# A change to a kernel

A Trainium2 kernel in raw Bass. Each change is traced through the code before it is run; then its result is given, and at the end why.

## The inputs

From the reference program:

~~~python
kernel_name = 'mk_seq_preln_d1_jaxref_r4_5e5b03'
~~~

The reference program's inputs, by name, type and shape:

~~~text
L0_attn_hidden_states: float32 [2, 2048, 256]
L0_attn_Wq: float32 [256, 256]
L0_attn_bq: float32 [256]
L0_attn_Wk: float32 [256, 256]
L0_attn_bk: float32 [256]
L0_attn_Wv: float32 [256, 256]
L0_attn_bv: float32 [256]
L0_attn_Wo: float32 [768, 256]
L0_attn_bo: float32 [256]
L0_attn_Wg: float32 [256, 3]
L0_attn_bg: float32 [3]
L0_attn_Wc: float32 [1024, 256]
L0_attn_bc: float32 [256]
L0_attn_Ws: float32 [256, 1]
L0_attn_bs: float32 [1]
L0_ffn_ln1_w: float32 [256]
L0_ffn_ln2_w: float32 [256]
L0_ffn_wqkv: float32 [384, 256]
L0_ffn_wo: float32 [256, 256]
L0_ffn_gate_w: float32 [8, 256]
L0_ffn_w13: float32 [8, 1024, 256]
L0_ffn_w2: float32 [8, 256, 512]
~~~

## The kernel

This version passes the check below. Parts that the changes do not touch are left out, as marked.

~~~python
from contextlib import ExitStack
import concourse.bass as bass
import numpy as np
from concourse import mybir
F32 = mybir.dt.float32
BF16 = mybir.dt.bfloat16
I32 = mybir.dt.int32
U32 = mybir.dt.uint32
ALU = mybir.AluOpType
ACT = mybir.ActivationFunctionType
AX = mybir.AxisListType
P = 128
B, L, H = 2, 2048, 256
C = H // P
T = B * L // P
TB = L // P
# ... lines 17 to 22 left out
NH, NKV, HD = 16, 4, 16
GRP = NH // NKV
# ... lines 25 to 27 left out
NEG = -1e30
# ... lines 29 to 31 left out
class Chain:
    def __init__(self, eng, sem, base=0):
        self.eng, self.sem, self.base, self.k = eng, sem, base, 0
    def at(self, base):
        self.base, self.k = base, 0
    def link(self, ins, apart=False):
        self.k += 1
        ins.then_inc(self.sem, 1)
        if apart:
            wait_apart(self.eng, self.sem, self.base + self.k)
        else:
            self.eng.wait_ge(self.sem, self.base + self.k)
# ... lines 44 to 47 left out
def build(nc, x, Wq, bq, Wk, bk, Wv, bv, Wo, bo, Wg, bg, Wc, bc, Ws, bs,
          ln1_w, ln2_w, wqkv, wo, gate_w, w13, w2, cos_t, sin_t, out):
    with ExitStack() as whole:
        def sb(name, shape, dt=F32, ctx=whole):
            return ctx.enter_context(nc.sbuf_tensor(name, shape, dt))
        def ps(name, shape, dt=F32, ctx=whole):
# ... lines 54 to 68 left out
        with ExitStack() as layer1:
            def sb1(name, shape, dt=F32):
                return sb(name, shape, dt, layer1)
            base = sb1("base", [P, T, H])
# ... lines 73 to 82 left out
            GS = sb1("GS", [P, T, 4])
# ... lines 84 to 88 left out
def stage1(nc, layer, sb, ps, sem, env):
    v = Names(env)
    x_rows, x1, base, xnT, ident, ones, GS = v.x_rows, v.x1, v.base, v.xnT, v.ident, v.ones, v.GS
    G = 4
    with ExitStack() as ctx:
# ... lines 94 to 106 left out
        with nc.Block() as block:
# ... lines 108 to 143 left out
            def _(pool):
# ... lines 145 to 148 left out
                nc.gpsimd.affine_select(out=ident[:, :], in_=ident[:, :], compare_op=ALU.not_equal, fill=1.0,
                                        base=0, pattern=[[-1, P]], channel_multiplier=1).then_inc(const1, 1)
                pool.sem_inc(base_copied, 1)
                with pool.Fori(0, T // G) as i:
                    wait_apart(pool, stats_done, G * i + G)
                    nc.gpsimd.tensor_scalar(rstd[:, 0, :], mv[:, 0, :, 1], 1e-5, None, ALU.add).then_inc(var_eps, 1)
# ... lines 155 to 158 left out
                    nc.gpsimd.tensor_copy(base[:, bass.ds(i * G, G), :], xf[:, :, :]).then_inc(base_copied, 1)
# ... lines 160 to 207 left out
def stage23(nc, layer, sb, ps, sem, env):
    v = Names(env)
    base, xnT, ident, ones, GS = v.base, v.xnT, v.ident, v.ones, v.GS
    with ExitStack() as ctx:
# ... lines 212 to 214 left out
        with ExitStack() as c2:
# ... lines 216 to 230 left out
            with nc.Block() as block:
# ... lines 232 to 239 left out
                def _(pe):
                    nc.tensor.transpose(pS32[:, :], GS[:, :, 3], ident[:, :]).then_inc(s32_T, 1)
                    n = 0
                    def bank():
# ... lines 244 to 246 left out
                    for b in range(B):
                        for m in range(C):
                            o = bank()
# ... lines 250 to 256 left out
                    for b in range(B):
                        pe.wait_ge(proj_out, 2 * b + 2)
                        for w in (v.wq_s, v.wk_s):
                            for m in range(C):
                                o = bank()
# ... lines 262 to 266 left out
                    for b in range(B):
                        for i in range(CT):
                            o = bank()[:, 0:H]
# ... lines 270 to 301 left out
                def _(dve):
# ... lines 303 to 306 left out
                    ch.link(nc.vector.tensor_scalar(eg[:, :, :], eg[:, :, :], 1.0, None, ALU.add))
                    ch.link(nc.vector.reciprocal(eg[:, :, :], eg[:, :, :]))
                    ch.link(nc.vector.reduce_sum(gsum[:, :], eg[:, :, :], AX.X))
                    ch.link(nc.vector.tensor_scalar(gsum[:, :], gsum[:, :], 1e-6, None, ALU.add))
# ... lines 311 to 317 left out
                    with dve.Fori(0, SEL // 8) as i:
                        ch.at(2 * i + done)
                        ch.link(nc.vector.max(best[:, :], work[:, :]), apart=True)
                        ch.link(nc.vector.match_replace(work[:, :], best[:, :], work[:, :], -3e38), apart=True)
                    ch.at(done + 2 * (SEL // 8))
                    least = best[:, 7:8]
                    ch.link(nc.vector.tensor_scalar(above[:, :], srow[:, :], least, 0.0, ALU.is_gt, ALU.add,
                                                    accum_out=need[:, 0:1]))
                    ch.link(nc.vector.tensor_scalar(equal[:, :], srow[:, :], least, None, ALU.is_equal))
                    ch.link(nc.vector.tensor_scalar(need[:, 1:2], need[:, 0:1], -1.0, float(SEL), ALU.mult, ALU.add))
                    ch.link(nc.vector.tensor_tensor_scan(cum[:, :], ones_row[:, :], equal[:, :], 0.0, ALU.mult, ALU.add))
                    ch.link(nc.vector.scalar_tensor_tensor(out=equal[:, :], in0=cum[:, :], scalar=need[:, 1:2],
                                                           in1=equal[:, :], op0=ALU.is_le, op1=ALU.mult))
                    ch.link(nc.vector.tensor_tensor(above[:, :], above[:, :], equal[:, :], ALU.add))
                    ch.link(nc.vector.tensor_tensor_scan(cum[:, :], ones_row[:, :], above[:, :], 0.0, ALU.mult, ALU.add))
                    nc.vector.tensor_tensor(srow[:, :], cum[:, :], above[:, :], ALU.mult).then_inc(place_ready, 1)
                    dve.wait_ge(place_T, 1)
                    nc.vector.tensor_scalar(PC[:, :, :], pPC[:, :, :], -1.0, None, ALU.add).then_inc(place_out, 1)
                    dve.wait_ge(place_out, 1)
        with ExitStack() as c3:
# ... lines 338 to 362 left out
            with nc.Block() as block:
                @block.gpsimd
                def _(pool):
                    nc.gpsimd.iota(iota_i[:, :], pattern=[[1, P]], base=0, channel_multiplier=0).then_inc(iota_in, 1)
# ... lines 367 to 369 left out
                    for t in list(range(0, TB * B, CT)):
                        last = nc.gpsimd.tensor_tensor(base[:, t:t + CT, :], base[:, t:t + CT, :],
                                                       v.bo_b[:, :].unsqueeze(1).to_broadcast([P, CT, H]), ALU.add)
                        last.then_inc(bo_in, 1)
                @block.tensor
                def _(pe):
                    for b in range(B):
# ... lines 377 to 379 left out
                        for c in range(C):
                            for t in range(TB):
                                last = nc.tensor.matmul(pX[:, c * P:(c + 1) * P], base[:, b * TB + t, c * P:(c + 1) * P],
# ... lines 383 to 481 left out
                def _(dve):
# ... lines 483 to 487 left out
                    def tile_max(n):
                        w = tiles[n][2] * P
                        dve.wait_ge(scores, n + 1)
                        nc.vector.reduce_max(nmax[:, n % 2, 0:1], pS[:, n % 2, 0:w], AX.X).then_inc(rowmax, 1)
# ... lines 492 to 506 left out
                    def tile_add(n):
# ... lines 508 to 513 left out
                        nc.vector.tensor_tensor(base[:, t, :], base[:, t, :], pO[:, :], ALU.add).then_inc(added, 1)
# ... lines 515 to 522 left out
def stage4(nc, layer, sb, ps, sem, env):
    v = Names(env)
    base, xnT, ident, GS, x1 = v.base, v.xnT, v.ident, v.GS, v.x1
# ... lines 526 to 535 left out
    with ExitStack() as ctx:
# ... lines 537 to 558 left out
        with nc.Block() as block:
            @block.gpsimd
            def _(pool):
                nc.gpsimd.memset(block_p[:, :, :], 0.0).then_inc(s.zero4, 1)
                for t in range(T):
                    k = t % 2
                    pool.wait_ge(s.z_mv, t + 1)
                    nc.gpsimd.tensor_scalar(rstd[:, k, 0:1], mv[:, k, 1:2], 0.25, 1e-6, ALU.mult, ALU.add).then_inc(s.pow_in, 1)
# ... lines 567 to 683 left out
            def _(dve):
                def most(t):
# ... lines 686 to 688 left out
                    nc.vector.tensor_reduce(nmax[:, t % 2, :], pS[:, t % 2, 0:WIN], AX.X, ALU.max,
# ... lines 690 to 704 left out
                def finish(t):
# ... lines 706 to 710 left out
                    nc.vector.scalar_tensor_tensor(out=z[:, k, :], in0=pO[:, k, 0:H], scalar=rr[:, k, 1:2],
                                                   in1=base[:, t, :], op0=ALU.mult, op1=ALU.add).then_inc(s.z_sum, 1)
# ... lines 713 to 718 left out
                def norm(t):
# ... lines 720 to 724 left out
                    nc.vector.scalar_tensor_tensor(out=x1[:, t, :], in0=z[:, k, :], scalar=rstd[:, k, 1:2],
                                                   in1=x1[:, t, :], op0=ALU.mult, op1=ALU.add).then_inc(s.x1_out, 1)
# ... lines 727 to 754 left out
        jrow, ej, before, rowf = (sb(n, [P, NTAB], F32, late) for n in ("jrow", "ej", "before", "rowf"))
# ... lines 756 to 772 left out
def stage5(nc, sb, ps, sem, env, base_env):
# ... lines 774 to 779 left out
    with ExitStack() as ctx:
# ... lines 781 to 801 left out
        def rotate(eng, ns, side, n):
# ... lines 803 to 818 left out
            ns.tensor_tensor(o[:, :, 1, :], yc[:, :, 1, :], ys[:, :, 0, :], ALU.add).then_inc(turned[side], 1)
        with nc.Block() as block:
# ... lines 821 to 888 left out
            def _(pool):
                def root(q):
                    four = slice(G * q, G * q + G)
                    pool.wait_ge(s.mv, G * q + G)
                    nc.gpsimd.tensor_scalar(vare[:, four], mv[:, four, 1], 1.0 + 1e-5, 1e-10, ALU.mult,
                                            ALU.add).then_inc(s.vare, 1)
# ... lines 895 to 905 left out
            def _(dve):
# ... lines 907 to 915 left out
                for n in range(3):
                    nc.vector.tensor_tensor_reduce(scaled[:, n, :], raw[:, n, :], ln1_b[:, :], 1.0, 0.0, ALU.mult, ALU.add,
# ... lines 918 to 941 left out
NPART = len(PARTS_Q)
ROWS = NPART * HD
CH = L // 512
# ... lines 945 to 951 left out
BANKS = 4
# ... lines 953 to 956 left out
def background():
    items = []
    for gi in range(NG):
        for c in range(CH):
            if c % 2 == 0:
                items += [("K", gi, c // 2)] + [("Q", gi, h, c // 2) for h in range(GRP)]
            items += [("U", gi, h, qt, part) for h in range(GRP) for qt in range(4 * c, 4 * c + 4) for part in range(c + 1)]
            items.append(("M", CH * gi + c))
    for k in range(CH * NG - 1):
        at = items.index(("M", k))
        items.insert(at + 10, items.pop(at))
    return items
def unit_width(qt, part):
    return min(512, (qt + 1) * P - 512 * part)
def cost(item):
    return unit_width(item[3], item[4]) + 110 if item[0] == "U" else 300
def schedule():
    items = background()
    done, total = [], 0
    for item in items:
        total += cost(item)
        done.append(total)
    ends, now = [], 0
    for gi, c, kt in STEPS:
        now += 512 - max(0, kt - 4 * c) * P + 64
        ends.append(now)
    through = [done[items.index(("M", k))] for k in range(CH * NG)]
    points = [(0.0, through[0])]
    for k in range(1, CH * NG):
        points.append((float(ends[max(0, first_step(k) - LEAD)]), through[k]))
    hull = []
    for x, y in points:
        while hull and hull[-1][0] == x:
            hull.pop()
        while len(hull) >= 2 and (hull[-1][1] - hull[-2][1]) * (x - hull[-2][0]) <= (y - hull[-2][1]) * (hull[-1][0] - hull[-2][0]):
            hull.pop()
        hull.append((x, y))
    before = [x for x, d in zip(items, done) if d <= through[0]]
    beside, at = [], len(before)
    for x in ends:
        upto = at
        if x >= hull[-1][0]:
            level = total
        else:
            level = next(a[1] + (b[1] - a[1]) * (x - a[0]) / (b[0] - a[0]) for a, b in zip(hull, hull[1:]) if x < b[0])
        while upto < len(items) and done[upto] <= level + 1e-6:
            upto += 1
        beside.append(items[at:upto])
        at = upto
    assert at == len(items)
    return before, beside
def contexts(s):
    if s >= 1 and STEPS[s - 1][2] == 0 and s > 1:
        return [CH * STEPS[s - 2][0] + STEPS[s - 2][1]]
    return []
class Plan:
    def __init__(self):
        self.before, self.beside = schedule()
        order = list(self.before)
        for s in range(len(STEPS)):
            order += self.beside[s] + [("O", k) for k in contexts(s)]
        order.append(("O", CH * NG - 1))
        self.bank, self.clear, self.count = {}, {}, {}
        counts = {"copied": 0, "mrow_out": 0, "unit_max": 0, "o_put": 0}
        last = [None] * BANKS
        for n, item in enumerate(order):
            by = {"K": "copied", "Q": "copied", "M": "mrow_out", "U": "unit_max", "O": "o_put"}[item[0]]
            counts[by] += 1
            self.bank[item], self.clear[item], self.count[item] = n % BANKS, last[n % BANKS], counts[by]
            last[n % BANKS] = (by, counts[by])
        self.units_through = {}
        for k in range(CH * NG):
            self.units_through[k] = max(self.count[x] for x in order if x[0] == "U" and CH * x[1] + x[3] // 4 == k)
        self.last_unit = {x: CH * x[1] + x[3] // 4 for x in order
                          if x[0] == "U" and self.count[x] == self.units_through[CH * x[1] + x[3] // 4]}
def stage6(nc, sb, ps, sem, env, base_env):
    v, u = Names(env), base_env
    QKV, ident = v.QKV, u.ident
    plan = Plan()
    NS_ = len(KSTEPS)
# ... lines 1037 to 1043 stand in the diff
        rem = sb("rem", [P, 2, TB, GRP * HD], F32, ctx)
        KT = sb("KT", [P, 2, L], BF16, ctx)
        QT = sb("QT", [P, 2, GRP, L], BF16, ctx)
        VV = sb("VV", [P, 2, TB, 32], F32, ctx)
        prob = sb("prob6", [P, 3, GRP, 512], F32, ctx)
        mx = sb("mx", [P, GRP, TB, CH], F32, ctx)
        mneg = sb("mneg", [P, 2, 4, GRP], F32, ctx)
        mrem = sb("mrem", [P, 2, 4, GRP], F32, ctx)
        mpart = sb("mpart", [P, TB, GRP, 3], BF16, ctx)
        mrow = sb("mrow", [GRP * 3, L], BF16, ctx)
        oS = sb("oS", [P, 512], F32, ctx)
        den = sb("den", [P, 4, GRP], F32, ctx)
        pS = ps("pS6", [P, NSC, 512], F32, ctx)
        pO = ps("pO6", [P, 512], F32, ctx)
        pM = ps("pM6", [P, BANKS, 512], F32, ctx)
        pMb = [pM[:, k, :].bitcast(BF16) for k in range(BANKS)]
        names = ("zero", "masks", "masks_b", "kparts", "vparts", "turn_mm", "copied", "unit_mm", "unit_max", "nmax",
                 "mparts", "m_mm", "mrow_out", "head_mm", "head_exp", "pv", "o_out", "o_mm", "den_out", "o_put",
                 "vv_init", "ones_in", "qchain", "mchain", "first_chain", "first_copied")
        s = Names({n: sem("c_" + n) for n in names})
        mrow_in = [sem(f"c_mrow_in{n}") for n in range(2)]
        def split(ns, ch, copied, src, parts, slots, rests):
            for part in range(3):
                at = [n for n in range(NPART) if slots[n] == part]
                now = src if part == 0 else rests[part - 1]
                ch.link(ns.tensor_copy(parts(at[0]), now), apart=True)
                for n in at[1:]:
                    ns.tensor_copy(parts(n), parts(at[0])).then_inc(copied, 1)
                if part < 2:
                    ch.link(ns.tensor_tensor(rests[part], now, parts(at[0]), ALU.subtract), apart=True)
        def split_queries(ns, ch, copied, t0, g, room):
            q = QKV[:, t0:t0 + TB, g * GRP * HD:(g + 1) * GRP * HD].rearrange("p t (h d) -> p t h d", d=HD)
            split(ns, ch, copied, q, lambda n: Qt[:, :, :, n * HD:(n + 1) * HD], PARTS_Q,
                  [r.rearrange("p t (h d) -> p t h d", d=HD) for r in room])
        with nc.Block() as block:
            @block.sync
            def _(sp):
                sp.wait_ge(s.ones_in, 1)
                for k in range(CH * NG):
                    par, cols = (k // CH) % 2, slice(512 * (k % CH), 512 * (k % CH) + 512)
                    sp.wait_ge(s.mrow_out, k + 1)
                    if k >= 2:
                        sp.wait_ge(mrow_in[k % 2], 64 * (k // 2))
                    for h in range(GRP):
                        sp.dma_start(QT[ROWS:ROWS + 3, par, h, cols], mrow[3 * h:3 * h + 3, cols]).then_inc(mrow_in[k % 2], 16)
                for n in range(2):
# ... lines 1090 to 1105 stand in the diff
                                        pattern=[[1, P]], channel_multiplier=-1).then_inc(s.masks, 1)
                pool.wait_ge(s.masks, 2)
                nc.gpsimd.tensor_copy(mask_kq[:, :], maskf[:, :]).then_inc(s.masks_b, 1)
                pool.wait_ge(s.vv_init, 1)
                ch = Chain(pool, s.qchain)
                mch = Chain(pool, s.mchain)
                def prepare(gi):
                    t0, g = gi // NKV * TB, gi % NKV
                    if gi >= 1:
                        pool.wait_ge(s.turn_mm, 10 * gi)
                    ch.at(10 * gi)
                    k = QKV[:, t0:t0 + TB, NH * HD + g * HD:NH * HD + (g + 1) * HD]
                    split(nc.gpsimd, ch, s.kparts, k, lambda n: Kt[:, :, n * HD:(n + 1) * HD], PARTS_K,
                          [rem[:, r, :, 0:HD] for r in range(2)])
                    if gi >= 1:
                        split_queries(nc.gpsimd, ch, s.kparts, t0, g, [rem[:, r] for r in range(2)])
                        assert ch.k == 10
                def values_in(gi):
                    t0, g = gi // NKV * TB, gi % NKV
                    if gi >= 2:
                        pool.wait_ge(s.pv, NS_ * (gi - 1))
                    at = (NH + NKV) * HD + g * HD
                    nc.gpsimd.tensor_copy(VV[:, gi % 2, :, 0:HD], QKV[:, t0:t0 + TB, at:at + HD]).then_inc(s.vparts, 1)
                def maxima_parts(k):
                    tiles = slice(4 * (k % CH), 4 * (k % CH) + 4)
                    pool.wait_ge(s.nmax, k + 1)
                    if k >= CH:
                        pool.wait_ge(s.m_mm, k - CH + 1)
                    m = mneg[:, k % 2]
                    mch.link(nc.gpsimd.tensor_copy(mpart[:, tiles, :, 0], m))
                    mch.link(nc.gpsimd.tensor_tensor(mrem[:, 0], m, mpart[:, tiles, :, 0], ALU.subtract))
                    mch.link(nc.gpsimd.tensor_copy(mpart[:, tiles, :, 1], mrem[:, 0]))
                    mch.link(nc.gpsimd.tensor_tensor(mrem[:, 1], mrem[:, 0], mpart[:, tiles, :, 1], ALU.subtract))
                    nc.gpsimd.tensor_copy(mpart[:, tiles, :, 2], mrem[:, 1]).then_inc(s.mparts, 1)
                prepare(0)
                values_in(0)
                for k in range(CH * NG):
                    maxima_parts(k)
                    gi = k // CH + 1
                    if k % CH == 1 and gi < NG:
                        prepare(gi)
                    if k % CH == 3 and gi < NG:
# ... lines 1148 to 1154 stand in the diff
                        name, count = plan.clear[item]
                        pe.wait_ge(s[name], count)
                    return plan.bank[item]
                def beside(item):
                    kind = item[0]
                    bank = take(item)
                    if kind == "M":
                        k = item[1]
                        pe.wait_ge(s.mparts, k + 1)
                        for j in range(4):
                            src = mpart[:, 4 * (k % CH) + j, :, :].rearrange("p h a -> p (h a)")
                            last = nc.tensor.transpose(pMb[bank][0:3 * GRP, j * P:(j + 1) * P], src, identb[:, :])
                        last.then_inc(s.m_mm, 1)
                        return
                    gi = item[1]
                    if kind in "KQ":
                        f = item[-1]
                        if kind == "K" or gi == 0:
                            pe.wait_ge(s.qchain, 10 * gi + 5)
                            pe.wait_ge(s.kparts, 6 * gi + 3)
                        if kind == "Q":
                            pe.wait_ge(s.qchain, 10 * gi + 10)
                            pe.wait_ge(s.kparts, 6 * gi + 6)
                        for j in range(8):
                            t = 8 * f + j
                            src = Kt[:, t, :] if kind == "K" else Qt[:, t, item[2], :]
                            last = nc.tensor.transpose(pMb[bank][0:ROWS, j * P:(j + 1) * P], src, identb[:, :])
                        last.then_inc(s.turn_mm, 1)
                        return
                    _, gi, h, qt, part = item
                    par = gi % 2
                    if part == 0 and qt % 8 == 0:
# ... lines 1187 to 1195 stand in the diff
                    par = gi % 2
                    lo = max(0, kt - 4 * c) * P
                    diag = kt >= 4 * c
                    if kt == 0 and pr == 0:
                        pe.wait_ge(mrow_in[c % 2], 64 * ((CH * gi + c) // 2) + 64)
                    for hh in range(2):
                        h = 2 * pr + hh
                        p = GRP * n + h
                        if p >= NSC:
                            pe.wait_ge(s.head_exp, p - NSC + 1)
                        last = nc.tensor.matmul(pS[:, p % NSC, lo:512], KT[0:ROWS + 3, par, kt * P:(kt + 1) * P],
                                                QT[0:ROWS + 3, par, h, 512 * c + lo:512 * c + 512], start=True,
                                                stop=not diag)
                        if diag:
                            last = nc.tensor.matmul(pS[:, p % NSC, lo:lo + P], identb[:, :], mask_kq[:, :], start=False,
                                                    stop=True)
                        last.then_inc(s.head_mm, 1)
                        if hh == 0:
                            between()
                def values(n):
                    gi, c, kt = STEPS[n]
                    lo = max(0, kt - 4 * c) * P
                    pe.wait_ge(s.head_exp, GRP * n + GRP)
                    if kt == 0:
                        if n:
                            pe.wait_ge(s.o_out, CH * gi + c)
                        pe.wait_ge(s.vparts, gi + 1)
                    for h in range(GRP):
                        last = nc.tensor.matmul(pO[32 * h:32 * h + 32, lo:512], VV[:, gi % 2, kt, :],
                                                prob[:, n % 3, h, lo:512], start=(kt == 0),
                                                stop=(kt == 4 * c + 3), tile_position=(0, 32 * h))
                    last.then_inc(s.pv, 1)
                def chunk_out(k):
                    pe.wait_ge(s.o_out, k + 1)
                    bank = take(("O", k))
                    for j in range(4):
                        last = nc.tensor.transpose(pM[:, bank, j * P:(j + 1) * P], oS[:, j * P:(j + 1) * P], ident[:, :])
                    last.then_inc(s.o_mm, 1)
                for item in plan.before:
                    beside(item)
                pair(0, 0, lambda: None)
                pair(0, 1, lambda: None)
                last_step = len(STEPS) - 1
                for n in range(len(STEPS)):
                    extra = plan.beside[n]
                    def some(place):
                        for x in extra[place * len(extra) // 5:(place + 1) * len(extra) // 5]:
                            beside(x)
                    some(0)
                    if n < last_step:
                        pair(n + 1, 0, lambda: some(1))
                    else:
                        some(1)
                    some(2)
                    if n:
                        values(n - 1)
                    some(3)
                    if n < last_step:
                        pair(n + 1, 1, lambda: some(4))
                    else:
                        some(4)
                    for k in contexts(n):
                        chunk_out(k)
                values(last_step)
                chunk_out(CH * NG - 1)
            @block.scalar
            def _(act):
                act.wait_ge(s.vv_init, 1)
                def beside(item):
                    bank = plan.bank[item]
                    if item[0] in "KQ":
                        par = item[1] % 2
                        act.wait_ge(s.turn_mm, plan.count[item])
                        cols = slice(item[-1] * 1024, item[-1] * 1024 + 1024)
                        dst = KT[0:ROWS, par, cols] if item[0] == "K" else QT[0:ROWS, par, item[2], cols]
                        nc.scalar.copy(dst, pMb[bank][0:ROWS, :]).then_inc(s.copied, 1)
                    if item[0] == "M":
                        k = item[1]
                        act.wait_ge(s.m_mm, k + 1)
                        if k >= CH:
                            act.wait_ge(mrow_in[k % 2], 64 * ((k - CH) // 2) + 64)
                        cols = slice(512 * (k % CH), 512 * (k % CH) + 512)
                        nc.scalar.copy(mrow[:, cols], pMb[bank][0:3 * GRP, 0:512]).then_inc(s.mrow_out, 1)
                for item in plan.before:
                    beside(item)
                def exponential(n, h):
                    gi, c, kt = STEPS[n]
                    lo = max(0, kt - 4 * c) * P
                    p = GRP * n + h
                    if n >= 3 and h == 0:
                        act.wait_ge(s.pv, n - 2)
                    act.wait_ge(s.head_mm, p + 1)
                    nc.scalar.activation(prob[:, n % 3, h, lo:512], pS[:, p % NSC, lo:512], ACT.Exp,
                                         scale=SCALE).then_inc(s.head_exp, 1)
                for h in range(GRP):
                    exponential(0, h)
                for n in range(len(STEPS)):
                    extra = plan.beside[n]
                    for place, head in enumerate((0, 1, None, 2, 3)):
                        for x in extra[place * len(extra) // 5:(place + 1) * len(extra) // 5]:
                            beside(x)
                        if n + 1 < len(STEPS) and head is not None:
                            exponential(n + 1, head)
            @block.vector
            def _(dve):
                nc.vector.memset(KT[ROWS:ROWS + 3, :, :], 1.0).then_inc(s.ones_in, 1)
                first = Chain(dve, s.first_chain)
                spare = prob[:, 0:2, :, :].rearrange("p r a n -> p r (a n)")
                split_queries(nc.vector, first, s.first_copied, 0, 0,
                              [spare[:, r, 0:TB * GRP * HD].rearrange("p (t n) -> p t n", t=TB) for r in range(2)])
                dve.wait_ge(s.first_copied, 3)
                dve.wait_ge(s.qchain, 5)
                dve.wait_ge(s.kparts, 3)
                dve.sem_inc(s.qchain, 5)
                dve.sem_inc(s.kparts, 3)
                def beside(item):
                    if item[0] != "U":
# ... lines 1313 to 1320 stand in the diff
                        dve.wait_ge(s.unit_max, plan.count[item])
                        if k >= 2:
                            dve.wait_ge(s.mparts, k - 1)
                        nc.vector.tensor_reduce(mneg[:, k % 2].rearrange("p t h -> p h t"),
                                                mx[:, :, 4 * c:4 * c + 4, 0:c + 1], AX.X, ALU.max,
                                                negate=True).then_inc(s.nmax, 1)
                def chunk(k, n):
                    dve.wait_ge(s.pv, n)
                    if k:
                        dve.wait_ge(s.o_mm, k)
                    nc.vector.tensor_copy(oS[:, :], pO[:, :]).then_inc(s.o_out, 1)
                def chunk_put(k):
                    gi, c = k // CH, k % CH
                    t0, g = gi // NKV * TB, gi % NKV
                    dve.wait_ge(s.o_mm, k + 1)
                    o = pM[:, plan.bank[("O", k)], :].rearrange("p (k h d) -> p k h d", k=4, h=GRP)
                    nc.vector.reciprocal(den[:, :, :], o[:, :, :, HD]).then_inc(s.den_out, 1)
                    dve.wait_ge(s.den_out, k + 1)
                    nc.vector.tensor_tensor(
                        QKV[:, t0 + 4 * c:t0 + 4 * c + 4, g * GRP * HD:(g + 1) * GRP * HD].rearrange("p k (h d) -> p k h d", d=HD),
                        o[:, :, :, 0:HD], den[:, :, :].unsqueeze(3).to_broadcast([P, 4, GRP, HD]),
                        ALU.mult).then_inc(s.o_put, 1)
                for item in plan.before:
                    beside(item)
                for n, (gi, c, kt) in enumerate(STEPS):
                    for x in plan.beside[n]:
                        beside(x)
                    for k in contexts(n):
                        chunk_put(k)
                    if n and kt == 0:
                        chunk(CH * gi + c - 1, n)
                chunk(CH * NG - 1, len(STEPS))
                chunk_put(CH * NG - 1)
CAP = B * L + P
MAXT = 2 * B * L // P + E
REC = H + 16
ID = H + E
NTAB = MAXT + 2
def stage7(nc, sb, ps, sem, env, base_env):
    v, u = Names(env), base_env
    x1, ident, ones, QKV = u.x1, u.ident, u.ones, v.QKV
    w13T, w2T = v.w13T, v.w2T
    G = 4
    NQ = T // G
    LATE = NQ + 3
    R = 4
    RP = 3
    N1 = E * 2 * FFN // P // 2
    N2 = E * H // P
    NW = N1 + N2
    with ExitStack() as ctx:
        mv = v.mv5
        rstd = QKV[:, :, REC + 8:REC + 13].rearrange("p t k -> p k t")
        slots = QKV[:, :, REC + 14:REC + 16].bitcast(I32)
        prior = QKV[:, :, REC + 16:REC + 24]
        xl = sb("xl7", [P, G, H], F32, ctx)
        junk = sb("junk7", [P, 2, H], BF16, ctx)
        aT = sb("aT7", [P, 2, 2, C, P], F32, ctx)
        hT = sb("hT7", [P, 2, 2, C, P], F32, ctx)
        ln2c = sb("ln2c", [P, C], F32, ctx)
        gws = sb("gws", [P, C, E], F32, ctx)
        raw = sb("raw8", [P, R, 512], F32, ctx)
        pad = sb("pad_rec", [P, REC], F32, ctx)
        tri = sb("tri", [P, P], F32, ctx)
        iota_i = sb("iota_i7", [P, E], I32, ctx)
        iota8 = sb("iota8", [P, E], F32, ctx)
        cmp = xl[:, :, :].rearrange("p g h -> p (g h)")[:, 0:E * NTAB].rearrange("p (e j) -> p e j", e=E)
        lg = sb("lg7", [P, G, E], F32, ctx)
        pr = sb("pr", [P, G, E], F32, ctx)
        red = sb("red7", [P, 5, G], F32, ctx)
        top = sb("top7", [P, G, 8], F32, ctx)
        topi = sb("topi7", [P, G, 8], U32, ctx)
        topf = sb("topf7", [P, G, 2], F32, ctx)
        wts = sb("wts7", [P, G, 2], F32, ctx)
        hot = sb("hot7", [P, 2, 2, G, E], F32, ctx)
        picked = sb("picked7", [P, 2, G, E], F32, ctx)
        both = sb("both7", [P, 2, G, E], F32, ctx)
        full = sb("full7", [P, E], F32, ctx)
        place = sb("place7", [P, G, E], F32, ctx)
        rowsf = sb("rowsf7", [P, G, 2], F32, ctx)
# ... lines 1401 to 1418 left out
        with nc.Block() as block:
# ... lines 1420 to 1443 left out
            def _(pool):
                def root1(q):
                    four = slice(G * q, G * q + G)
                    nc.gpsimd.tensor_scalar(rstd[:, 0, four], mv[:, four, 1], 1e-5, None, ALU.add).then_inc(s.eps1, 1)
# ... lines 1448 to 1450 left out
                def root2(q):
                    four = slice(G * q, G * q + G)
                    pool.wait_ge(s.square, G * q + G)
                    nc.gpsimd.tensor_scalar(rstd[:, 3, four], rstd[:, 2, four], 1.0 / H, 1e-5, ALU.mult,
                                            ALU.add).then_inc(s.eps2, 1)
# ... lines 1456 to 1458 left out
                def residual(q):
# ... lines 1460 to 1462 left out
                    nc.gpsimd.tensor_tensor(x1[:, four, :], x1[:, four, :], QKV[:, four, 0:H], ALU.add).then_inc(s.resid, 1)
                def scatter(q, first, count):
# ... lines 1465 to 1468 left out
                    for n in range(first, first + count):
# ... lines 1470 to 1475 left out
                nc.gpsimd.iota(iota_i[:, :], pattern=[[1, E]], base=0, channel_multiplier=0).then_inc(s.consts, 1)
                nc.gpsimd.memset(tri[:, :], 1.0).then_inc(s.consts, 1)
                nc.gpsimd.iota(v.jrow_i[:, :], pattern=[[1, NTAB]], base=0, channel_multiplier=0).then_inc(s.consts, 1)
# ... lines 1479 to 1481 left out
                nc.gpsimd.affine_select(out=tri[:, :], in_=tri[:, :], compare_op=ALU.is_gt, fill=0.0, base=0,
                                        pattern=[[1, P]], channel_multiplier=-1).then_inc(s.tri_in, 1)
                nc.gpsimd.memset(pad[:, :], 0.0).then_inc(s.ids_in, 1)
                pool.wait_ge(s.ids_in, 1)
                nc.gpsimd.iota(pad[:, ID:ID + 1].bitcast(I32), pattern=[[0, 1]], base=B * L,
                               channel_multiplier=1).then_inc(s.pad_in, 1)
                nc.gpsimd.iota(QKV[:, :, ID:ID + 1].bitcast(I32).rearrange("p t a -> p (t a)"), pattern=[[P, T]], base=0,
                               channel_multiplier=1).then_inc(s.ids_in, 1)
# ... lines 1490 to 1589 left out
            def _(act):
# ... lines 1591 to 1609 left out
                def squares(q):
                    act.wait_ge(s.x2, G * q + G)
                    for t in range(G * q, G * q + G):
                        if t >= 2:
                            act.wait_ge(s.square, t - 1)
                        nc.scalar.activation(junk[:, t % 2, :], QKV[:, t, 0:H], ACT.Square,
# ... lines 1616 to 1652 left out
            def _(dve):
# ... lines 1654 to 1658 left out
                def attended(q):
                    for t in range(G * q, G * q + G):
# ... lines 1661 to 1664 left out
                        nc.vector.tensor_tensor(QKV[:, t, 0:H], xl[:, t % G, :], pX[:, t % G, :], ALU.add).then_inc(s.x2, 1)
# ... lines 1666 to 1668 left out
                def soften(q):
# ... lines 1670 to 1676 left out
                    route.link(nc.vector.reduce_max(red[:, 0, :], lg[:, :, :], AX.X))
# ... lines 1678 to 1687 left out
                def choose(q):
                    dve.wait_ge(s.ex, q + 1)
                    route.link(nc.vector.reduce_sum(red[:, 1, :], pr[:, :, :], AX.X))
# ... lines 1691 to 1706 left out
                    nc.vector.tensor_tensor(both[:, q % 2], hot[:, q % 2, 0], hot[:, q % 2, 1], ALU.add).then_inc(s.onehot, 1)
                    dve.wait_ge(s.onehot, q + 1)
                    for t in range(G):
# ... lines 1710 to 1714 left out
                        nc.vector.tensor_tensor(after, prior[:, G * q + t, :], both[:, q % 2, t, :],
                                                ALU.add).then_inc(s.priors, 1)
                    route.link(nc.vector.tensor_tensor(red[:, 3, :], top[:, :, 0], top[:, :, 1], ALU.add))
# ... lines 1718 to 1722 left out
                    nc.vector.tensor_tensor(QKV[:, G * q:G * q + G, H:H + E], picked[:, 0], picked[:, 1],
                                            ALU.add).then_inc(s.share, 1)
                def settle(q):
                    dve.wait_ge(s.ranks, q + 1)
                    dve.wait_ge(s.share, q + 1)
                    nc.vector.scalar_tensor_tensor(out=place[:, :, :], in0=iota8[:, :].unsqueeze(1).to_broadcast([P, G, E]),
                                                   scalar=float(CAP), in1=ranks_at, op0=ALU.mult,
                                                   op1=ALU.add).then_inc(s.place, 1)
# ... lines 1731 to 1733 left out
                    route.link(nc.vector.reduce_sum(rowsf[:, :, :].rearrange("p k a -> p a k"), picked[:, :, :, :], AX.X))
# ... lines 1735 to 1758 left out
def tables(nc, tc, v, s, counts, iota8, cmp):
    count = counts[:, :]
    tc.link(nc.vector.scalar_tensor_tensor(out=v.padf[:, :], in0=iota8[:, :], scalar=float(CAP), in1=count,
                                           op0=ALU.mult, op1=ALU.add))
    nc.vector.tensor_copy(v.pad_at[:, :], v.padf[:, :]).then_inc(s.pads_known, 1)
    tc.link(nc.vector.tensor_scalar(v.steps[:, :], v.jrow[:, 0:T], float(P), None, ALU.mult))
    tc.link(nc.vector.tensor_tensor(cmp[:, :, 0:T], v.steps[:, :].unsqueeze(1).to_broadcast([P, E, T]),
                                    count.unsqueeze(2).to_broadcast([P, E, T]), ALU.is_lt))
    tc.link(nc.vector.reduce_sum(v.ntile[:, :], cmp[:, :, 0:T], AX.X))
    tc.link(nc.vector.tensor_copy(v.ends[:, 0:1], v.ntile[:, 0:1]))
    for e in range(1, E):
        tc.link(nc.vector.tensor_tensor(v.ends[:, e:e + 1], v.ends[:, e - 1:e], v.ntile[:, e:e + 1], ALU.add))
    tc.link(nc.vector.tensor_tensor(cmp[:, :, :], v.jrow[:, :].unsqueeze(1).to_broadcast([P, E, NTAB]),
                                    v.ends[:, :].unsqueeze(2).to_broadcast([P, E, NTAB]), ALU.is_ge))
    tc.link(nc.vector.reduce_sum(v.ej[:, :], cmp[:, :, :].rearrange("p e j -> p j e"), AX.X))
    tc.link(nc.vector.tensor_tensor(cmp[:, :, :], cmp[:, :, :], v.ntile[:, :].unsqueeze(2).to_broadcast([P, E, NTAB]),
                                    ALU.mult))
    tc.link(nc.vector.reduce_sum(v.before[:, :], cmp[:, :, :].rearrange("p e j -> p j e"), AX.X))
    tc.link(nc.vector.tensor_tensor(v.rowf[:, :], v.jrow[:, :], v.before[:, :], ALU.subtract))
    tc.link(nc.vector.tensor_scalar(v.rowf[:, :], v.rowf[:, :], float(P), None, ALU.mult))
    tc.link(nc.vector.scalar_tensor_tensor(out=v.rowf[:, :], in0=v.ej[:, :], scalar=float(CAP), in1=v.rowf[:, :],
                                           op0=ALU.mult, op1=ALU.add))
# ... lines 1781 to 1784 left out
def stage8(nc, sb, ps, sem, env, base_env):
    v, u = Names(env), base_env
    ident = u.ident
    with ExitStack() as ctx:
        w13T, w2T = v.w13T, v.w2T
        with ExitStack() as c2:
# ... lines 1791 to 1822 left out
            with nc.Block() as block:
# ... lines 1824 to 1836 left out
                def _(pool):
# ... lines 1838 to 1840 left out
                    def put(j, k, first=False):
# ... lines 1842 to 1845 left out
                        nc.gpsimd.indirect_dma_start(
                            out=v.acc[:, :], out_offset=bass.IndirectOffsetOnAxis(ap=tail[:, k, E:E + 1], axis=0),
                            in_=y[:, k, :], in_offset=None, compute_op=ALU.add).then_inc(y_put, 16)
# ... lines 1849 to 1983 left out
        args.append(nc.dram_tensor(name, a.shape, mybir.dt.from_np(a.dtype), kind="ExternalInput").ap())
# ... lines 1985 to 1988 left out
~~~

## The check

Each version is built for the chip and then run in the instruction-level simulator with its race detector on. The run must end, and the outputs must be finite and agree with the reference within bounds. A version can fail by a data race, a semaphore race, a deadlock, NaN or inf, wrong values, a read of memory that it has not written, or a refusal by the build. The simulator fills memory that was never written with NaN and refuses most reads of bytes that still belong to an earlier tile.

## Change 1, to the kernel above

~~~diff
--- before.py
+++ after.py
@@ -1037,7 +1037,8 @@
     with ExitStack() as ctx:
         identb = sb("identb", [P, P], BF16, ctx)
         maskf = sb("maskf", [P, P], F32, ctx)
-        mask_qk = sb("mask_qk", [P, P], BF16, ctx)
+        mask_row = sb("mask_row", [P, 512], F32, ctx)
+        junk = sb("junk6", [P, 2, 512], BF16, ctx)
         mask_kq = sb("mask_kq", [P, P], BF16, ctx)
         Qt = sb("Qt", [P, TB, GRP, ROWS], BF16, ctx)
         Kt = sb("Kt", [P, TB, ROWS], BF16, ctx)
@@ -1090,16 +1091,13 @@
                     sp.wait_ge(mrow_in[n], 32 * CH * NG)
             @block.gpsimd
             def _(pool):
-                nc.gpsimd.memset(maskf[:, :], 0.0).then_inc(s.zero, 1)
+                nc.gpsimd.memset(mask_row[:, :], 0.0).then_inc(s.zero, 1)
                 nc.gpsimd.memset(VV[:, :, :, :], 0.0).then_inc(s.zero, 1)
                 nc.gpsimd.tensor_copy(identb[:, :], ident[:, :]).then_inc(s.masks_b, 1)
                 pool.wait_ge(s.zero, 2)
-                nc.gpsimd.affine_select(out=maskf[:, :], in_=maskf[:, :], compare_op=ALU.is_ge, fill=NEG, base=0,
-                                        pattern=[[-1, P]], channel_multiplier=1).then_inc(s.masks, 1)
+                nc.gpsimd.affine_select(out=mask_row[:, 384:512], in_=mask_row[:, 384:512], compare_op=ALU.is_ge, fill=NEG,
+                                        base=0, pattern=[[-1, P]], channel_multiplier=1).then_inc(s.masks, 1)
                 nc.gpsimd.memset(VV[:, :, :, HD:HD + 1], 1.0).then_inc(s.vv_init, 1)
-                pool.wait_ge(s.masks, 1)
-                nc.gpsimd.tensor_copy(mask_qk[:, :], maskf[:, :]).then_inc(s.masks_b, 1)
-                pool.wait_ge(s.masks_b, 2)
                 nc.gpsimd.memset(maskf[:, :], 0.0).then_inc(s.zero, 1)
                 pool.wait_ge(s.zero, 3)
                 nc.gpsimd.affine_select(out=maskf[:, :], in_=maskf[:, :], compare_op=ALU.is_ge, fill=NEG, base=0,
@@ -1148,7 +1146,7 @@
                         values_in(gi)
             @block.tensor
             def _(pe):
-                pe.wait_ge(s.masks_b, 3)
+                pe.wait_ge(s.masks_b, 2)
                 pe.wait_ge(s.ones_in, 1)
                 def take(item):
                     if plan.clear[item] is not None:
@@ -1187,9 +1185,7 @@
                         pe.wait_ge(s.copied, plan.count[("Q", gi, h, qt // 8)])
                     w = unit_width(qt, part)
                     last = nc.tensor.matmul(pM[:, bank, 0:w], QT[0:ROWS, par, h, qt * P:(qt + 1) * P],
-                                            KT[0:ROWS, par, 512 * part:512 * part + w], start=True, stop=part < qt // 4)
-                    if part == qt // 4:
-                        last = nc.tensor.matmul(pM[:, bank, w - P:w], identb[:, :], mask_qk[:, :], start=False, stop=True)
+                                            KT[0:ROWS, par, 512 * part:512 * part + w], start=True, stop=True)
                     last.then_inc(s.unit_mm, 1)
                 def pair(n, pr, between):
                     gi, c, kt = STEPS[n]
@@ -1313,8 +1309,18 @@
                         return
                     _, gi, h, qt, part = item
                     dve.wait_ge(s.unit_mm, plan.count[item])
-                    nc.vector.reduce_max(mx[:, h, qt, part:part + 1], pM[:, plan.bank[item], 0:unit_width(qt, part)],
-                                         AX.X).then_inc(s.unit_max, 1)
+                    w = unit_width(qt, part)
+                    if part == qt // 4:
+                        if plan.count[item] <= 2:
+                            dve.wait_ge(s.masks, 1)
+                        else:
+                            dve.wait_ge(s.unit_max, plan.count[item] - 2)
+                        nc.vector.tensor_tensor_reduce(junk[:, plan.count[item] % 2, 0:w], pM[:, plan.bank[item], 0:w],
+                                                       mask_row[:, 512 - w:512], 1.0, -3e38, ALU.add, ALU.max,
+                                                       mx[:, h, qt, part:part + 1]).then_inc(s.unit_max, 1)
+                    else:
+                        nc.vector.reduce_max(mx[:, h, qt, part:part + 1], pM[:, plan.bank[item], 0:w],
+                                             AX.X).then_inc(s.unit_max, 1)
                     if item in plan.last_unit:
                         k = plan.last_unit[item]
                         c = k % CH
~~~

### Trace

1. The diff, in order.
   - Allocation: `mask_qk` (BF16, 256 B per partition) goes. `mask_row` [P, 512] F32 (2048 B) and `junk6` [P, 2, 512] BF16 (2048 B) come.
   - Pool setup: the first memset now fills `mask_row`. The first `affine_select` works on columns 384:512 of it. The wait on `s.masks` 1, the copy into `mask_qk` and the wait on `s.masks_b` 2 go.
   - PE start: `s.masks_b` 3 becomes 2.
   - PE unit: the second matmul adding the mask goes, and the only matmul has `stop=True`.
   - DVE unit: diagonal units use `tensor_tensor_reduce` with `mask_row`, writing `junk` and `mx`. The others keep `reduce_max`. New waits are on `s.masks` and `s.unit_max`.

2. `s.zero` count. `memset(mask_row)` gives 1 and `memset(VV)` gives 2, then `pool.wait_ge(s.zero, 2)` stands before the select that rewrites columns 384:512. `memset(maskf)` gives 3, and `pool.wait_ge(s.zero, 3)` precedes the second select. Each select reads memory whose memset has completed, and columns 0:384 of `mask_row` hold 0.0.

3. Removed Pool waits. The old wait on `s.masks_b` 2 kept `memset(maskf)` from overwriting bytes that the `mask_qk` copy was reading. Now nothing reads `maskf` before that memset, which is its first write. The old wait on `s.masks` 1 guarded the same copy's read. Neither removed wait protected anything that remains on Pool. `VV` column HD is written after `zero` 2, as before.

4. `s.masks_b` count. The `identb` copy gives 1. The `mask_kq` copy gives 2 and is issued after `pool.wait_ge(s.masks, 2)`. There are only these two increments, so `pe.wait_ge(s.masks_b, 2)` needs both, and no wait for 3 remains in the printed code. PE can pass, and it then sees `identb` and `mask_kq` whole.

5. Could `dve.wait_ge(s.masks, 1)` be met by the second select while the first is still writing `mask_row`? No wait on `masks` stands between the two selects now, and the Trainium skill's GPSIMD page warns that consecutive Pool instructions are not a barrier between cores. The DVE line before it is `dve.wait_ge(s.unit_mm, plan.count[item])`. The first `unit_mm` increment comes from PE after `masks_b` reached 2. That needs the `mask_kq` copy, which was issued after `masks` reached 2. Both selects have therefore completed before DVE gets to the new wait. Which increment meets the 1 no longer matters, since both precede it.

6. Which units pass without the masks wait? Among the units, `background()` begins at gi=0, c=0 with (h=0, qt=0, part=0), (h=0, qt=1, part=0) and so on. With c=0, part is 0 and qt//4 is 0, so all are diagonal. Counts 1 and 2 take the masks branch. Moving "M" items does not change the order of units. Count 3 waits for `unit_max` 1. It also follows its own `unit_mm` wait, so `mask_row` stays ordered.

7. Junk slots. Count 1 writes slot 1, count 2 slot 0, and count 3 slot 1 after `unit_max` >= 1. Count 4 writes slot 0 after `unit_max` >= 2. Past the first chunk, for example qt=4, part=0 is a plain reduction and part=1 is diagonal. The diagonal one at count n waits for n-2, while only n-1 may be unfinished, and n-1 uses the other slot or none. The last writer of slot n%2 is at n-2 or earlier, and the VectorE queue is strict FIFO with each start held behind the pipeline, so `unit_max` n-2 covers it. The increments waited on were issued earlier by the same engine, so the wait cannot block for ever. `junk` is never read.

8. Mask alignment. For qt=0, w=128 and `mask_row[:, 384:512]` is exactly the triangle. For qt=3, w=512 and the whole row is used, zeros first and then the triangle. For qt=6, part=1, w=896-512=384, so columns 128:512 are used, 256 zeros and then the triangle. For qt=15, part=3, w=2048-1536=512. The triangle always meets the last P keys, as `pM[:, bank, w - P:w]` did. The select keeps p - j >= 0 (query row p, key column j) and fills -1e30 elsewhere, with the same pattern, base and multiplier as before. The diagonal entry stays, so every row has a finite real maximum.

9. Operand legality and meaning. The passing call `tensor_tensor_reduce(scaled..., raw..., ln1_b..., 1.0, 0.0, ALU.mult, ALU.add, ...` fixes the argument order as scale, initial value, op0, op1, then presumably the accumulator. Here that gives scale 1.0, initial value -3e38, add, max. The initial value is a finite fp32 below every score. One input is PSUM and one SBUF, which meets the rule of at most one PSUM tensor input (the skill's PSUM page). The output is SBUF, so the 4-byte write rule does not apply. All operands start at partition 0. -1e30 in BF16 is finite. Does the BF16 output meet a low-precision check? The reduced value goes to `mx`, F32, and max loses nothing; only the discarded stream is BF16. Whether the builder tests that stream's dtype cannot be read from the printed lines, so it stays a small risk.

10. PSUM. The unit matmul has `start=True` and writes 0:w whole, and DVE reads exactly 0:w. `last.then_inc(s.unit_mm, 1)` now sits on the only matmul. Bank reuse still goes through `plan.clear` on `unit_max`, incremented by both DVE branches once each, so the counts match `plan.count`. Cross-engine sharing of a bank is unchanged.

11. `mx` use. Before the `mneg` reduction DVE waits `unit_max` at the item's count, after the accumulator write has completed. The next group's write to the same `mx` cell comes many DVE instructions after the reduction's read on one FIFO queue.

12. Space. Growth is 4096 - 256 = 3840 B per partition. The printed stage buffers come to roughly 106 KB with NPART 6, beside `x1` (32768 B) and `QKV` (apparently 49152 B). Other live buffers are left out, so the total cannot be formed; those visible stay well below about 208 KiB. The names `mask_row` and `junk6` clash with none printed.

13. Weighing. No ordering, count, mask or PSUM fault was found. The riskiest new access is the DVE read of `mask_row`, closed by `dve.wait_ge(s.unit_mm, ...)` behind `pe.wait_ge(s.masks_b, 2)`. The reuse of `junk` is closed by the `unit_max` wait at count - 2. What remains is a build refusal over unseen space or the BF16 stream output. The version is expected to pass.

Verdict before the run: it passes the check (chance of passing: 86 in 100).

### Result

The version passed the check. It also gave the right result on a Trainium2 chip.

## Why change 1 passed

A near version failed with a data race:

~~~text
RaceCondition: Single-core race (core 0)
WRITE(junk6) without proper synchronization with prior op WRITE(junk6) which is DVE instruction #699, but this WRITE is only synchronized with DVE instructions through #698.
Prior Instruction I-16613 : DVE TENSOR_TENSOR_REDUCE_ADD_MAX wait:S[c_masks]>=1 out=[dt.bfloat16@junk6_set+512:[[1024, 128], [1, 128]], dt.float32@mx_set:[[256, 128], [1, 1]]] in=[dt.float32@pM6_set+512:[[2048, 128], [1, 128]], dt.float32@mask_row_set+384:[[512, 128], [1, 128]], -300000000000000000000000000000000000000, 1] isa_opcode=174 verify=True op_name=TENSOR_TENSOR_REDUCE_ADD_MAX rd1_en=True subdim=0 shape=CustomDveShape.TTSS imm2=0.0 row=2 perf_max=0 stateful=False 
[cut]
~~~

From that version to this one:

~~~diff
--- before.py
+++ after.py
@@ -1312,5 +1312,8 @@
                     w = unit_width(qt, part)
                     if part == qt // 4:
-                        dve.wait_ge(s.masks, 1)
+                        if plan.count[item] <= 2:
+                            dve.wait_ge(s.masks, 1)
+                        else:
+                            dve.wait_ge(s.unit_max, plan.count[item] - 2)
                         nc.vector.tensor_tensor_reduce(junk[:, plan.count[item] % 2, 0:w], pM[:, plan.bank[item], 0:w],
                                                        mask_row[:, 512 - w:512], 1.0, -3e38, ALU.add, ALU.max,
~~~

The place most likely to break is the scratch output `junk`. It is never read, yet two slots serve every diagonal unit, so the unit of count n rewrites the slot that n-2 may have written. `dve.wait_ge(s.unit_max, plan.count[item] - 2)` keeps this ordered: both branches increment `unit_max` once per unit, so the wait passes only when unit n-2 has completed, and the last writer of the slot is n-2 or earlier. Counts 1 and 2 are the first writers of their slots and need only `masks`.

The near version had only `dve.wait_ge(s.masks, 1)`. Its message names the earlier write: slot 1 (`junk6_set+512`), width 128, `mask_row_set+384`, bank 1. That fits count 1 (h=0, qt=0), the sixth item of the order, since 5 % 4 = 1. The later write is not printed; it is likely count 3, synchronized only through #698 while #699 is needed.

The deciding rule comes from the message: program order on VectorE does not order two writes to the same bytes. The Trainium skill says something related: the DRAIN is no data-visibility fence. Whether the near version would harm a chip run was not run.

`mask_row` is safe because the first `unit_mm` follows `masks_b` 2, which follows `masks` 2.

The trace in hindsight. The forecast was right. Step 7 decided it: the n-2 wait covers the slot's last writer. Its words "each start held behind the pipeline" are false: by the Trainium skill's VectorE page an instruction that is not held starts earlier. The semaphore alone closes the step.

Step 11 closes on "one FIFO queue". The near message shows that this is not enough for two writes, and nothing printed shows that it is enough for a write after a read. `dve.wait_ge(s.mparts, k - 1)` does order it: two chunks after reduction k it needs `mparts` k+1, hence `nmax` k+1, and the same `mx` cell is rewritten four chunks later.

Step 9 guessed the accumulator argument and left the BF16 stream open; the pass settles both. Step 12 rested on left-out buffers; its roughly 106 KB recounts to 106176 bytes, and the pass settles the space.

To carry over. When a fused VectorE instruction gains a discarded scratch output with rotating slots, check that a semaphore wait covers the previous writer of the same slot, even on one engine and even if nothing reads the scratch.
